# A change to a kernel

A Trainium2 kernel in Tile. Each change is traced through the code before it is run; then its result is given, and at the end why.

## The inputs

The reference program's inputs, by name, type and shape:

~~~text
x: float32 [4, 512, 512]
ctx_2048: float32 [4, 1024, 512]
mask_BxS2_bk0: bool [4, 1024]
g_xattn: float32 [2]
g_ffn: float32 [2]
L0_ffn_router_w: float32 [8, 512]
L0_ffn_wg: float32 [8, 512, 512]
L0_ffn_wu: float32 [8, 512, 512]
L0_ffn_wd: float32 [8, 512, 512]
L1_xattn_Wq: float32 [512, 512]
L1_xattn_bq: float32 [512]
L1_xattn_Wk: float32 [512, 512]
L1_xattn_bk: float32 [512]
L1_xattn_Wv: float32 [512, 512]
L1_xattn_bv: float32 [512]
L1_xattn_Wo: float32 [512, 512]
L1_xattn_bo: float32 [512]
L1_ffn_w1: float32 [8, 512, 2048]
L1_ffn_b1: float32 [8, 2048]
L1_ffn_w2: float32 [8, 2048, 512]
L1_ffn_b2: float32 [8, 512]
~~~

## The kernel

This version passes the check below. Parts that the changes do not touch are left out, as marked.

~~~python
from contextlib import ExitStack
import concourse.bass as bass
import concourse.tile as tile
from concourse import mybir
from concourse.masks import make_identity
from concourse._compat import with_exitstack
FP = mybir.dt.float32
BF = mybir.dt.bfloat16
F8 = mybir.dt.float8e4
U8 = mybir.dt.uint8
U32 = mybir.dt.uint32
AF = mybir.ActivationFunctionType
# ... lines 13 to 15 left out
P = 128
MAGIC = 12582912.0
NEG = -1.0e30
# ... lines 19 to 47 left out
):
    nc = tc.nc
    B, S, D = x.shape
    M = mem.shape[1]
    E = wgT.shape[0]
    F = w1.shape[2]
    NT = S // P
# ... lines 55 to 59 left out
    CAP = S // E
    HALF = 512
    def pool(stack, name, bufs=1, side=None, space=None):
# ... lines 63 to 81 left out
    xs = []
    for b in range(B):
        xt = xpool.tile([P, NT, D], FP, tag=f"x{b}", name=f"x{b}")
        xs.append(xt)
# ... lines 86 to 90 left out
    gate_f0, gate_f1 = gates[:, 2:3], gates[:, 3:4]
# ... lines 92 to 107 left out
    def ln_part(b, j, tag):
# ... lines 109 to 111 left out
        nc.vector.bn_stats(bn, xs[b][:, j, :])
        nc.vector.bn_aggr(mv_of[b][:, j, :], bn)
    def tables(var, w, tag):
        lv = stat.tile([P, w], FP, tag=f"lv{w}", name=f"lv_{tag}")
        nc.scalar.activation(lv, var, AF.Ln, bias=eps_c)
        r0 = stat.tile([P, w], FP, tag=f"r0{w}", name=f"r0_{tag}", bufs=4)
        nc.scalar.activation(r0, lv, AF.Exp, scale=-0.5)
# ... lines 119 to 139 left out
    def normalise(dst, b, j, mean, rstd):
        nc.vector.tensor_scalar(
            dst, xs[b][:, j, :], mean, rstd, ALU.subtract, ALU.mult
        )
    def evacuate(i, dst, src):
        if i % 2:
            nc.vector.tensor_copy(dst, src)
        else:
            nc.scalar.copy(dst, src)
    ET = mybir.EngineType
    NQ = B * NT
    NS = NQ + E - 1
    RW = 2 * D + 4
    ROOM = NQ * P
# ... lines 154 to 160 left out
    oh_all = sortp.tile([P, NQ, E], BF, tag="oh_all", name="oh_all")
    rank_all = sortp.tile([P, NQ], FP, tag="rank_all", name="rank_all")
# ... lines 163 to 165 left out
    pos = const.tile([P, NQ], U32, tag="pos", name="pos")
# ... lines 167 to 199 left out
    def place_of(n):
        return (n // NT + 1) % B, n % NT
    back_of = {}
    def fetch_row(back, b, j):
        t = ((b - 1) % B) * NT + j
# ... lines 205 to 209 left out
    def add_row(b, j, eng):
        xt = xs[b][:, j, :]
        eng.tensor_tensor(xt, xt, back_of.pop((b, j)), ALU.add)
    row_stats = {}
    def row_0(j):
        add_row(0, j, nc.vector)
        bn = stat.tile([P, 6], FP, tag="bn", name=f"bn_r_{j}")
        nc.vector.bn_stats(bn, xs[0][:, j, :])
# ... lines 218 to 226 left out
    def ln_tile(n, tag):
        b, j = place_of(n)
        bn = sst.tile([P, 6], FP, tag="bn", name=f"bn_{tag}_{n}")
        nc.vector.bn_stats(bn, xs[b][:, j, :])
# ... lines 231 to 235 left out
        nc.scalar.activation(lv, mv[:, 1:2], AF.Ln, bias=eps_t)
        r0 = sst.tile([P, 1], FP, tag="r01", name=f"r0_{tag}_{n}")
        nc.scalar.activation(r0, lv, AF.Exp, scale=-0.5)
# ... lines 239 to 245 left out
    def normalise_tile(dst, n, mv, rstd):
        b, j = place_of(n)
        nc.vector.tensor_scalar(
            dst, xs[b][:, j, :], mv[:, 0:1], rstd, ALU.subtract, ALU.mult
        )
    with ExitStack() as st:
        rawp = pool(st, "raw")
        wk = pool(st, "a_work", bufs=2)
# ... lines 254 to 259 left out
        scale0 = 1.0 / float(D) ** 0.5
# ... lines 261 to 265 left out
        def load_x(p):
            b = place_of(p * NT)[0]
            nc.sync.dma_start(out=xs[b], in_=x[b].rearrange("(t p) d -> p t d", p=P))
        def load_memT(p):
# ... lines 270 to 272 left out
            )
            nc.sync.dma_start(out=t, in_=memT[b].rearrange("(k p) m -> p k m", p=P))
            mk8 = wk.tile([P, M], U8, tag="mk8", name=f"mk8_{b}", bufs=1)
            nc.sync.dma_start(out=mk8, in_=mask[b : b + 1, :].to_broadcast([P, M]))
            mem_of[p] = [t, None, mk8, None, None]
        def load_first():
            b = place_of(0)[0]
            x_0 = x[b].rearrange("(t p) d -> p t d", p=P)
            memT_0 = memT[b].rearrange("(k p) m -> p k m", p=P)
            mem_0 = mem[b].rearrange("(c p) d -> p c d", p=P)
            mk8 = wk.tile([P, M], U8, tag="mk8", name=f"mk8_{b}", bufs=1)
            nc.scalar.dma_start(out=mk8, in_=mask[b : b + 1, :].to_broadcast([P, M]))
            t = memp.tile([P, NK, M], FP, tag="memT", name=f"memT_{b}", bufs=1)
            m = memp.tile([P, NM, D], FP, tag="mem", name=f"mem_{b}")
            nc.sync.dma_start(out=xs[b][:, 0, :], in_=x_0[:, 0, :])
            for h in range(M // HALF):
                for k in range(0, NK, 2):
                    nc.sync.dma_start(
                        out=t[:, k : k + 2, bass.ts(h, HALF)],
                        in_=memT_0[:, k : k + 2, bass.ts(h, HALF)],
                    )
                nc.sync.dma_start(
                    out=xs[b][:, 1 + 2 * h : min(3 + 2 * h, NT), :],
                    in_=x_0[:, 1 + 2 * h : min(3 + 2 * h, NT), :],
                )
            for c in range(0, NM, 4):
                nc.sync.dma_start(out=m[:, c : c + 4, :], in_=mem_0[:, c : c + 4, :])
            mem_of[0] = [t, m, mk8, None, None]
        def load_mem(p):
            b = place_of(p * NT)[0]
            t = memp.tile([P, NM, D], FP, tag="mem", name=f"mem_{b}")
            nc.sync.dma_start(out=t, in_=mem[b].rearrange("(c p) d -> p c d", p=P))
            mem_of[p][1] = t
# ... lines 306 to 312 stand in the diff
            nc.vector.tensor_reduce(valid, mem_of[p][2], AX.X, ALU.max)
            gv = sst.tile([P, 1], FP, tag="gv", name=f"gv_{p}")
            nc.vector.tensor_tensor(gv, valid, gate_x0, ALU.mult)
            mem_of[p][4] = gv
        def weight_load(q, eng=nc.sync):
            if q >= NWT:
                name, w = (("k", WkT), ("v", WvT), ("q", WqT), ("o", WoT))[q - NWT]
                t = w3_all[:, q % 4, :].rearrange("p (k o) -> p k o", k=NK)
                nc.sync.dma_start(out=t, in_=w.rearrange("(k p) o -> p k o", p=P))
                proj[name] = t
                return
            e, k = divmod(q, 3)
            raw = w3_all[:, q % 4, :]
            eng.dma_start(
                out=raw.rearrange("p (c f) -> p c f", c=NK),
                in_=(wgT, wuT, wdT)[k][e].rearrange("(c p) f -> p c f", p=P),
            )
            raw_of[q] = raw
        def weight_sum(q):
            asum = sst.tile([P, 1], FP, tag="asum", name=f"asum_{q}")
            junk = rawp.tile([P, NK * D], BF, tag="junk", name=f"junk_{q}", bufs=1)
            nc.scalar.activation(junk, raw_of[q], AF.Abs, accum_out=asum)
            asum_of[q] = asum
        def weight_scale(q):
            e, k = divmod(q, 3)
            tot = ps_1.tile([P, 512], FP, tag="tot", name=f"tot_{q}")
            nc.tensor.matmul(
                tot[:, 0:1], lhsT=ones, rhs=asum_of.pop(q), start=True, stop=True
            )
            m = wmean[:, k, e : e + 1]
            nc.vector.tensor_scalar(
                m, tot[:, 0:1], 1.0 / (D * D), Q_EPS, ALU.mult, ALU.max
            )
# ... lines 346 to 350 left out
        def weight_store(q):
            e, k = divmod(q, 3)
            t = rawp.tile([P, NK * D], F8, tag="tern", name=f"t_{q}", bufs=3)
            nc.scalar.activation(t, raw_of.pop(q), AF.Copy, bias=-MAGIC, saturate=False)
# ... lines 355 to 357 left out
        def prepare(n):
            mv, rstd = ln_tile(n, "a")
            xn = wk.tile([P, D], FP, tag="xn", name=f"a_xn_{n}")
            normalise_tile(xn, n, mv, rstd)
            xn_of[n] = xn
        def turn_x(n):
# ... lines 364 to 367 left out
            xnT = wk.tile([P, NK, P], FP, tag="xnT", name=f"a_xnT_{n}")
            nc.scalar.copy(xnT, tp)
# ... lines 370 to 381 left out
        def softmax(n):
            bias = mem_of[n // NT][3]
            pr = wk.tile([P, M], FP, tag="pr", name=f"a_pr_{n}")
            mx = sst.tile([P, 1], FP, tag="mx", name=f"a_mx_{n}")
            nc.vector.tensor_tensor_reduce(
                out=pr, in0=s_of.pop(n), in1=bias, scale=scale0, scalar=-3.0e38,
# ... lines 388 to 392 left out
            nc.scalar.activation(pr, pr, AF.Exp, bias=nmx, accum_out=rs)
            pr_of[n] = pr, rs
        def turn_p(n):
            pr = pr_of[n][0]
            prT = wk.tile([P, NM, P], FP, tag="prT", name=f"a_prT_{n}")
            for h in range(NM // 4):
# ... lines 399 to 401 left out
                nc.scalar.copy(prT[:, bass.ts(h, 4), :], tp)
# ... lines 403 to 414 left out
        def finish(n, o_ps):
            b, j = place_of(n)
            rr = sst.tile([P, 1], FP, tag="rr", name=f"a_rr_{n}")
            nc.vector.reciprocal(rr, pr_of.pop(n)[1])
            co = sst.tile([P, 1], FP, tag="co", name=f"a_co_{n}")
            nc.vector.tensor_tensor(co, rr, mem_of[n // NT][4], ALU.mult)
            nc.vector.scalar_tensor_tensor(
                xs[b][:, j, :], o_ps, co, xs[b][:, j, :], ALU.mult, ALU.add
            )
        def early_keys(ps, h, ks=range(NK)):
            for k in ks:
                nc.tensor.matmul(
                    ps[:, bass.ts(h, HALF)], lhsT=proj["k"][:, k, 0:P],
                    rhs=mem_of[B - 1][0][:, k, bass.ts(h, HALF)],
                    start=(k == 0), stop=(k == NK - 1),
                )
        route_of = {}
        def route_1(n):
            mv, rstd = ln_tile(n, "b")
            xn = wk.tile([P, D], FP, tag="bxn", name=f"b_xn_{n}")
            normalise_tile(xn, n, mv, rstd)
            am = sst.tile([P, 1], FP, tag="am", name=f"b_am_{n}")
            nc.vector.tensor_reduce(am, xn, AX.X, ALU.max, apply_absolute_value=True)
            route_of[n] = xn, am
        def route_2(n):
            xn, am = route_of[n]
            tp = ps_1.tile([P, NK, P], FP, tag="tpx", name=f"b_tp_{n}")
            for k in range(NK):
                nc.tensor.transpose(tp[:, k, :], xn[:, bass.ts(k, P)], ident)
            xnT = wk.tile([P, NK, P], FP, tag="bxnT", name=f"b_xnT_{n}", bufs=1)
            nc.scalar.copy(xnT, tp)
            amc = sst.tile([P, 1], FP, tag="amc", name=f"b_amc_{n}")
            nc.vector.tensor_scalar(amc, am, Q_EPS, None, ALU.max)
            ra = sst.tile([P, 1], FP, tag="ra", name=f"b_ra_{n}")
            nc.vector.reciprocal(ra, amc)
            sx = sst.tile([P, 1], FP, tag="sx", name=f"b_sx_{n}")
# ... lines 451 to 457 stand in the diff
            nc.gpsimd.tensor_scalar(rx, amc, 1.0 / 127.0, None, ALU.mult)
            nc.gpsimd.tensor_scalar(
                row[:, 2 * D : RW].bitcast(FP), rx, rx, rx, ALU.mult, ALU.mult
            )
            route_of[n] = xnT, row
        def route_3(n):
            xnT, row = route_of[n]
            lg_ps = ps_1.tile([P, 512], FP, tag="lg", name=f"b_lgp_{n}")
            for k in range(NK):
                nc.tensor.matmul(
                    lg_ps[:, 0:E], lhsT=xnT[:, k, :], rhs=rT[:, k, :],
                    start=(k == 0), stop=(k == NK - 1),
                )
            lg = sst.tile([P, E], FP, tag="lg", name=f"b_lg_{n}")
            nc.vector.tensor_copy(lg, lg_ps[:, 0:E])
            m8 = sst.tile([P, 8], FP, tag="m8", name=f"b_m8_{n}")
            nc.vector.max(m8, lg)
            i8 = sst.tile([P, 8], U32, tag="i8", name=f"b_i8_{n}")
            nc.vector.max_index(i8, m8, lg)
            idx = sst.tile([P, 1], FP, tag="idx", name=f"b_idx_{n}")
            nc.vector.tensor_copy(idx, i8[:, 0:1])
            nc.vector.tensor_scalar(oh_all[:, n, :], iota_e, idx, None, ALU.is_equal)
        def route_4(n):
            nonlocal oh_sum
            oh = oh_all[:, n, :]
            rk_ps = ps_1.tile([P, 512], FP, tag="lg", name=f"b_rkp_{n}")
            nc.tensor.matmul(
                rk_ps[:, 0:E], lhsT=earlier, rhs=oh, start=True, stop=(n == 0)
            )
            if n:
                nc.tensor.matmul(
                    rk_ps[:, 0:E], lhsT=ones_b, rhs=oh_sum, start=False, stop=True
                )
            if n == NQ - 1:
                cnt_ps = rk_ps[:, E : 2 * E]
                nc.tensor.matmul(cnt_ps, lhsT=ones_b, rhs=oh_sum, start=True, stop=False)
                nc.tensor.matmul(cnt_ps, lhsT=ones_b, rhs=oh, start=False, stop=True)
                nc.vector.tensor_copy(cnt, cnt_ps)
            else:
                total = sst.tile([P, E], BF, tag="oh_sum", name=f"b_ohsum_{n}")
                if n:
                    nc.gpsimd.tensor_tensor(total, oh_sum, oh, ALU.add)
                else:
                    nc.gpsimd.tensor_copy(total, oh)
                oh_sum = total
            mine = sst.tile([P, E], FP, tag="mine", name=f"b_mine_{n}")
            nc.vector.tensor_tensor(mine, rk_ps[:, 0:E], oh, ALU.mult)
            nc.vector.tensor_reduce(rank_all[:, n : n + 1], mine, AX.X, ALU.add)
            place = sst.tile([P, E], FP, tag="place", name=f"b_place_{n}")
            nc.vector.tensor_tensor(place, room_e, oh, ALU.mult)
            plc = sst.tile([P, 1], FP, tag="plc", name=f"b_plc_{n}")
            nc.vector.tensor_reduce(plc, place, AX.X, ALU.add)
            to = sst.tile([P, 1], U32, tag="to", name=f"b_to_{n}")
            nc.vector.tensor_tensor(to, plc, rank_all[:, n : n + 1], ALU.add)
            row = route_of.pop(n)[1]
            nc.gpsimd.indirect_dma_start(
                out=rows_d[:, :], out_offset=bass.IndirectOffsetOnAxis(ap=to[:, :], axis=0),
                in_=row[:, :], in_offset=None,
            )
        NWT = 3 * E
        def some_weights(h):
            q = h - 2
            if 0 <= q < NWT:
                weight_store(q)
            if 4 <= q + 4 < NWT + 4:
                weight_load(q + 4)
            if 0 <= q + 1 < NWT:
                weight_scale(q + 1)
            if 0 <= q + 2 < NWT:
                weight_sum(q + 2)
        load_first()
        nc.scalar.preload_act_table_set("natural_log_exp_and_others")
        prepare(0)
        set_mask(0)
        h = 0
        for n in range(-2, NQ):
            if 0 <= n < NQ:
                turn_p(n)
            if n >= 0:
                some_weights(h)
# ... lines 538 to 545 stand in the diff
                turn_x(n + 2)
            if n == -2:
                for q in range(4):
                    weight_load(q, nc.scalar)
                nc.scalar.activation(gates, graw, AF.Tanh)
                nc.scalar.preload_act_table_set("natural_log_exp_and_others")
            if n == -1:
                set_valid(0)
            if 0 <= n + 1 < NQ:
                softmax(n + 1)
            if n + 3 < NQ:
                prepare(n + 3)
            if n >= 0 and n % 4 != 3:
                some_weights(h)
                h += 1
            if n == NQ - 1:
                break
            if 0 <= n - 2 < NQ:
                route_3(n - 2)
            if 0 <= n < NQ:
# ... lines 566 to 571 stand in the diff
                load_mem((n + 5) // NT)
            if n >= 0 and (n + 4) % NT == 0 and n + 4 < NQ:
                set_mask((n + 4) // NT)
            if n >= 0 and (n + 3) % NT == 0 and n + 3 < NQ:
                set_valid((n + 3) // NT)
        n = NQ - 1
        def between(c):
            if c == 0:
                route_3(n - 2)
            elif c == 4:
                route_2(n - 1)
                route_4(n - 2)
            elif c == 5:
                route_3(n - 1)
        finish(n, readout(n, between))
        route_1(n)
        k0_ps = ps_s.tile([P, M], FP, tag="s", name="c_k_0")
        early_keys(k0_ps, 0)
        route_2(n)
        route_4(n - 1)
        early_keys(k0_ps, 1, range(0, 2))
        route_3(n)
        early_keys(k0_ps, 1, range(2, NK))
        route_4(n)
        kT_all = memp.tile([P, NK, M], FP, tag="mem", name="c_kT")
        v_all = memp.tile([P, NM, D], FP, tag="memT", name="c_v", bufs=1)
        acc_all = memp.tile([P, 4, 2, S], FP, tag="mem", name="c_acc")
        nc.scalar.activation(kT_all[:, 0, :], k0_ps, AF.Identity, bias=bk_t[:, 0:1])
    wk_t, wv_t, wq_t, wo_t = (proj[k] for k in "kvqo")
    memT_of = {0: mem_of[B - 1][0]}
    with ExitStack() as st:
        wk = pool(st, "b_work", bufs=2)
        wt_p = pool(st, "b_wt", bufs=3)
# ... lines 605 to 613 left out
        def keys_0(o, n, ps, ks=range(NK)):
# ... lines 615 to 620 left out
            if k == NK - 1:
                nc.scalar.activation(
                    kT_all[:, o, bass.ts(n, HALF)], ps, AF.Identity, bias=bk_t[:, o : o + 1]
                )
        def values_0(c, ps):
# ... lines 626 to 630 left out
            nc.scalar.copy(v_all[:, c, :], ps)
# ... lines 632 to 636 left out
        def fetch(i):
            row = wk.tile([P, RW], U8, tag="row", name=f"b_row_{i}", bufs=4)
# ... lines 639 to 699 left out
        def turn(src, tag, i, copy):
# ... lines 701 to 703 left out
            dst = wk.tile([P, NK, P], BF, tag=tag, name=f"b_{tag}_{i}")
            copy(dst, tp)
# ... lines 706 to 724 left out
        def square(i):
            r = wk.tile([P, D], FP, tag="r", name=f"b_r_{i}")
# ... lines 727 to 729 left out
        def gate(i):
            r = h_of[i]
            h = wk.tile([P, D], FP, tag="h", name=f"b_h_{i}", bufs=3)
# ... lines 733 to 745 left out
        def whole_1(i):
            h, kh = h_of[i]
            nc.scalar.activation(h, h, AF.Identity, bias=magic, scale=kh)
        def whole_2(i):
            h, _ = h_of.pop(i)
            hi = wk.tile([P, D], BF, tag="hi", name=f"b_hi_{i}", bufs=3)
# ... lines 752 to 762 left out
        def store_y(i):
            y = wk.tile([P, D], FP, tag="y", name=f"b_ys_{i}", bufs=3)
# ... lines 765 to 780 left out
        mine = small([P, NQ, E], "mine")
        nc.vector.tensor_tensor(
            mine, oh_all, off.unsqueeze(1).to_broadcast([P, NQ, E]), ALU.mult
        )
        posf = small([P, NQ], "posf")
        nc.vector.tensor_reduce(posf, mine, AX.X, ALU.add)
        nc.vector.tensor_tensor(pos, posf, rank_all, ALU.add)
        for i in range(-1, NS + 4):
# ... lines 789 to 803 left out
            if i + 1 < NS:
                row = row_of[i + 1][:, 0 : 2 * D].bitcast(BF)
                xT_of[i + 1] = turn(row, "xT", i + 1, nc.scalar.copy)
                if i == -1:
                    keys_0(1, 1, k_1b, range(2, NK))
            if hT is not None:
                down(i - 3, hT)
            if 0 <= i < NS:
                gate(i)
        keys_0(2, 0, bank("g0", "k_2a"))
        keys_0(2, 1, bank("g1", "k_2b"))
        for j in range(NT):
            back = wk.tile([P, D], FP, tag="y" if j < 3 else "h", name=f"b_back_{j}", bufs=3)
            fetch_row(back, 0, j)
        row_0(0)
        row_0(1)
        values_0(1, bank("y", "vp_1"))
        row_0(2)
        row_0(3)
        values_0(2, bank("g0", "vp_2"))
    sort_stack.close()
    with ExitStack() as st:
        big = pool(st, "c_big")
        wk = pool(st, "c_work", bufs=2)
        ps_s = ps_t = pool(st, "c_ps_r", bufs=7, space=PSUM)
        ps_o = pool(st, "c_ps_o", bufs=1, space=PSUM)
        scale1 = 1.0 / float(HD) ** 0.5
        EB = 9
        ET = mybir.EngineType
        st.enter_context(
            tc.manual_schedule(engines={ET.PE, ET.Activation, ET.DVE, ET.Pool})
        )
        NG = B * NK
# ... lines 837 to 842 stand in the diff
        for i in range(2):
            t = big.tile([P, NT, 4, HD], BF, tag=f"pc{i}", name=f"c_pc_{i}")
            nc.gpsimd.memset(t, 0.0)
            pieces.append(t)
        kT_of = {g: kT_all[:, g % NK, :] for g in range(NG)}
        qT_of, oT_of = {}, {}
        mxn_of, mT_of, e_of, acc_of, ou_of, rec_of = {}, {}, {}, {}, {}, {}
        stats_of, xn_of, xnT_of = {}, {}, {}
        o_bank = ps_o.tile([P, S], FP, tag="o", name="c_o")
        def load_memory(b):
            t = memc.tile([P, NK, M], FP, tag="memT", name=f"c_memT_{b}", bufs=1)
            nc.sync.dma_start(out=t, in_=memT[b].rearrange("(k p) m -> p k m", p=P))
            memT_of[b] = t
        def normalise_q(b, j, mean=None, rstd=None):
            if j == 0:
                xnT_of[b] = [
                    big.tile([P, 2, S], FP, tag="e", name=f"c_xnT_{b}_{i}", bufs=EB)
                    for i in range(2)
                ]
            xn_of[b, j] = wk.tile([P, D], FP, tag="xn", name=f"c_xn_{b}_{j}")
            if mean is None:
                mean, rstd = (v[:, j : j + 1] for v in stats_of[b])
            normalise(xn_of[b, j], b, j, mean, rstd)
        def turn_q(b, j):
            xn = xn_of.pop((b, j))
            tp = ps_s.tile([P, 4, P], FP, tag="s", name=f"c_tpx_{b}_{j}")
            for k in range(NK):
                nc.tensor.transpose(tp[:, k, :], xn[:, bass.ts(k, P)], ident)
            for i in range(2):
                evacuate(i, xnT_of[b][i][:, :, bass.ts(j, P)], tp[:, 2 * i : 2 * i + 2, :])
        def project_q(b):
            xnT = xnT_of.pop(b)
            for o in range(NK):
# ... lines 876 to 881 left out
                qT = big.tile([P, S], FP, tag="qT", name=f"c_qT_{b}_{o}", bufs=6)
# ... lines 883 to 889 left out
        def project_k(g, n, h=None):
# ... lines 891 to 901 left out
                return
            del open_of["k", g, n]
            nc.scalar.activation(
                kT_of[g][:, bass.ts(n, HALF)], ps, AF.Identity, bias=bk_t[:, o : o + 1]
            )
        def project_v(b, c, h=None):
            if h != 1:
                open_of["v", b, c] = ps_s.tile([P, 512], FP, tag="s", name=f"c_vp_{b}_{c}")
            ps = open_of["v", b, c]
            for k in part(h):
                nc.tensor.matmul(
                    ps, lhsT=memT_of[b][:, k, bass.ts(c, P)], rhs=wv_t[:, k, :],
                    start=(k == 0), stop=(k == NK - 1),
                )
            if h == 0:
                return
            del open_of["v", b, c]
            nc.scalar.copy(v_all[:, c, :], ps)
        def project_out(b):
            for j in range(NT):
                ps = ps_s.tile([P, 512], FP, tag="s", name=f"c_out_{b}_{j}")
                for o in range(NK):
                    nc.tensor.matmul(
                        ps, lhsT=oT_of[b * NK + o][:, bass.ts(j, P)], rhs=wo_t[:, o, :],
                        start=(o == 0), stop=(o == NK - 1),
                    )
                y = wk.tile([P, D], FP, tag="xn", name=f"c_y_{b}_{j}")
                nc.vector.tensor_tensor(y, ps, bo_t, ALU.add)
                nc.vector.scalar_tensor_tensor(
                    xs[b][:, j, :], y, gate_x1, xs[b][:, j, :], ALU.mult, ALU.add
                )
        def score_pairs(t):
            todo_t = todo_s = ()
# ... lines 935 to 941 stand in the diff
                jn, ph = divmod(ks, 2)
                j, n = divmod(jn, 2)
                if ks == 0:
                    mxn_of[gs] = stat.tile(
                        [P, NT, 4, 2], FP, tag="cmxn", name=f"c_mxn_{gs}"
                    )
                todo_s = (2 * ph, 2 * ph + 1)
            s_of, t_of = {}, {}
            for i in todo_s:
                r = slice(i * HD, (i + 1) * HD)
                s_of[i] = ps_s.tile([P, HALF], FP, tag="s", name=f"c_s_{u}_{i}")
                nc.tensor.matmul(
                    s_of[i], lhsT=qT_of[gs][r, bass.ts(j, P)],
                    rhs=kT_of[gs][r, bass.ts(n, HALF)], start=True, stop=True,
                )
            for i in todo_t:
                r = slice(i * HD, i * HD + 3)
                t_of[i] = ps_t.tile([P, S], FP, tag="s", name=f"c_t_{t}_{i}")
                nc.tensor.matmul(
                    t_of[i], lhsT=ones_bf[r, :], rhs=mT_of[g][r, :], start=True, stop=False
                )
            for i in todo_t:
                r = slice(i * HD, (i + 1) * HD)
                nc.tensor.matmul(
# ... lines 966 to 975 stand in the diff
                )
        def split_maxima(g):
            mxn, pc = mxn_of.pop(g), pieces[g % 2]
            mm = stat.tile([P, NT, 4], FP, tag="cmm", name=f"c_mm_{g}")
            nc.vector.tensor_reduce(mm, mxn, AX.X, ALU.max)
            nm = stat.tile([P, NT, 4], FP, tag="cnm", name=f"c_nm_{g}")
            nc.gpsimd.tensor_scalar(nm, mm, -1.0, None, ALU.mult)
            for i in range(3):
                nc.gpsimd.tensor_copy(pc[:, :, :, i], nm)
                if i < 2:
                    nc.gpsimd.tensor_tensor(nm, nm, pc[:, :, :, i], ALU.subtract)
        def turn_maxima(g):
            tp = ps_s.tile([P, NT, P], BF, tag="s", name=f"c_mtp_{g}")
            for j in range(NT):
                nc.tensor.transpose(
                    tp[:, j, :], pieces[g % 2][:, j].rearrange("p i d -> p (i d)"), ident_bf
                )
            mT = wk.tile([P, S], BF, tag="mT", name=f"c_mT_{g}")
            nc.scalar.copy(mT, tp.rearrange("p j q -> p (j q)"))
            mT_of[g] = mT
        def weigh(g, c, h):
            b, o = divmod(g, NK)
            hs = bass.ts(h, S // 2)
            for i in range(4):
                nc.tensor.matmul(
                    o_bank[i * HD : (i + 1) * HD, hs],
                    lhsT=v_all[:, c, bass.ts(o * 4 + i, HD)],
                    rhs=e_of[g * U + 2 * c + i // 2][:, i % 2, hs],
                    start=(c == 0 and h == 0), stop=(c == NM - 1 and h == 1),
                )
            if c == NM - 1 and h == 1:
                ou_of[g] = wk.tile([P, S], FP, tag="ou", name=f"c_ou_{g}", bufs=1)
                nc.scalar.copy(ou_of[g], o_bank)
        def last_odd(t):
            return (NG - 1) * U <= t < NG * U and t % 2
        def add_chunks(t):
            g, k = divmod(t, U)
            c, p = divmod(k, 2)
            if c % 4 == 0:
                return
            eng = nc.vector if last_odd(t) else nc.gpsimd
            if c % 4 == 1:
                acc = acc_all[:, (2 * (c // 4) + p) % 4]
                acc_of[g, c // 4, p] = acc
                eng.tensor_tensor(acc, e_of[t - 2], e_of[t], ALU.add)
# ... lines 1021 to 1026 stand in the diff
                nc.tensor.matmul(
                    ps[i * HD : (i + 1) * HD, :], lhsT=ones[:, 0:HD],
                    rhs=acc_of[g, h, i // 2][:, i % 2, :], start=True, stop=True,
# ... lines 1030 to 1040 stand in the diff
            if q == NT - 1:
                oT = big.tile([P, S], FP, tag="oT", name=f"c_oT_{g}", bufs=5)
# ... lines 1043 to 1049 stand in the diff
            nc.sync.dma_start(
                out=t[:, 1], in_=w1[0, :, 0:D].rearrange("(k p) f -> p k f", p=P)
            )
            xt = w3p.tile([P, NK, B, S], FP, tag="w3", name="d_xnT")
            return t[:, 0], t[:, 1], xt
        def normal_d(b, j, mean, rstd):
            xn = wk.tile([P, D], FP, tag="xn", name=f"d_xn_{b}_{j}")
            nc.vector.tensor_scalar(
                xn, xs[b][:, j, :], mean, rstd, ALU.subtract, ALU.mult
            )
            return xn
        def turn_d(pool_, tag, b, j, xn, eng):
            tp = pool_.tile([P, NK, P], FP, tag=tag, name=f"d_tp_{b}_{j}")
            for k in range(NK):
                nc.tensor.transpose(tp[:, k, :], xn[:, bass.ts(k, P)], ident)
            if eng is None:
                return tp
            leave_d(tp, b, j, eng)
        def leave_d(tp, b, j, eng):
            dst = d_xnT[:, :, b, bass.ts(j, P)]
            if eng is nc.scalar:
                nc.scalar.copy(dst, tp)
            else:
                nc.vector.tensor_copy(dst, tp)
        def ln_last(j):
            bn = stat.tile([P, 6], FP, tag="bn", name=f"bn_e_{j}")
            nc.vector.bn_stats(bn, xs[B - 1][:, j, :])
            mv = stat.tile([P, 2], FP, tag="mv1", name=f"mv_e_{j}", bufs=4)
            nc.vector.bn_aggr(mv, bn)
            return mv[:, 0:1], rsqrt(mv[:, 1:2], 1, f"e_{j}", nc.vector)
        def out_begin(j):
            ps = ps_s.tile([P, 512], FP, tag="s", name=f"c_out_{B - 1}_{j}")
            for o in range(NK - 1):
                nc.tensor.matmul(
                    ps, lhsT=oT_of[NG - NK + o][:, bass.ts(j, P)], rhs=wo_last[:, o, :],
# ... lines 1085 to 1087 left out
        def out_end(j):
            nc.tensor.matmul(
                out_of[j], lhsT=oT_of[NG - 1][:, bass.ts(j, P)], rhs=wo_last[:, NK - 1, :],
                start=False, stop=True,
            )
            xt = xs[B - 1][:, j, :]
            nc.vector.scalar_tensor_tensor(
                xt, out_of.pop(j), gate_x1, xt, ALU.mult, ALU.add
            )
        def divide_last(j, ps):
            q = bass.ts(j, P)
            g = NG - 1
            if j == 0:
                oT_of[g] = big.tile([P, S], FP, tag="oT", name=f"c_oT_{g}", bufs=5)
            rq = rec_of[g][:, q]
# ... lines 1103 to 1105 left out
        LEAD = AHEAD + 2
        early = {}
        for i, (f, args) in enumerate(
            [(project_v, (0, c)) for c in (5, 6, 7)] + [(project_k, (3, n)) for n in range(2)]
        ):
            for h in range(2):
                early[4 * i + 2 * h - AHEAD + 1] = (f, args, h)
# ... lines 1113 to 1115 left out
        normal_0(0)
        normal_0(1)
        turn_q(0, 0)
        project_v(0, 3)
        turn_q(0, 1)
        normal_0(2)
        normal_0(3)
        project_v(0, 4)
        turn_q(0, 2)
        turn_q(0, 3)
        bvx = big.tile([P, 2, S], FP, tag="e", name="c_bvx", bufs=EB)[:, 0, :].rearrange(
            "p (k q) -> p k q", k=NK
        )
        nc.gpsimd.tensor_copy(bvx, bv_t.unsqueeze(2).to_broadcast([P, NK, P]))
        ps = ps_s.tile([P, 512], FP, tag="s", name="c_bias")
        for k in range(NK):
            nc.tensor.matmul(
                ps, lhsT=bvx[:, k, :], rhs=wo_t[:, k, :], start=(k == 0), stop=(k == NK - 1)
            )
        nc.vector.tensor_tensor(bo_t, bo_t, ps, ALU.add)
        for t in range(-LEAD, NG * U + LAG):
            for j in range(NT):
                d = t + LEAD + NT + 1 - j
                if d % (NK * U) == 0 and 1 <= d // (NK * U) < B:
                    b = d // (NK * U)
                    normalise_q(b, j)
                d = t + LEAD + NT - j
                if d % (NK * U) == 0 and 1 <= d // (NK * U) < B:
                    turn_q(d // (NK * U), j)
            if (t + LEAD) % U == 0 and 0 <= t + LEAD < NG * U:
                g = (t + LEAD) // U
                if g % NK == 0:
                    project_q(g // NK)
# ... lines 1149 to 1155 stand in the diff
                )
            if 0 <= d < 12:
# ... lines 1158 to 1164 stand in the diff
                f(*args, h)
            for b, w, d in [(1, 4, t + LEAD)] + [(b, 8, t + 84 - b * NK * U) for b in (2, 3)]:
                if 0 <= d < 4 * w and d % w == 0:
                    back = wk.tile([P, D], FP, tag="xn", name=f"b_back_{b}_{d}")
                    fetch_row(back, b, d // w)
                if 0 <= d < 4 * w and d % w == w // 2 + 1:
                    add_row(b, d // w, nc.gpsimd)
                if w < d < 5 * w and d % w == 1:
# ... lines 1173 to 1178 stand in the diff
                add_chunks(t - 2)
            if (t + 5) % U == 0 and 0 <= (t + 5) // U < NG:
                split_maxima((t + 5) // U)
            if (t + 2) % U == 0 and 0 <= (t + 2) // U < NG:
                turn_maxima((t + 2) // U)
            if 0 <= t - LAG < NG * U:
                g, k = divmod(t - LAG, U)
# ... lines 1186 to 1198 stand in the diff
                if b < B:
                    load_memory(b)
            d = t - 24
            if d >= 0 and d % U < NT and d // U < NG - 1:
                divide(d // U, d % U)
            d = t - 29
            if 0 <= d < (NG - 1) * U and d % (NK * U) == (NK - 1) * U:
                project_out(d // (NK * U))
            if t == NG * U - 38:
                wo_last, w1_first, d_xnT = reuse_memory()
            for b, t0 in ((0, 104), (1, 168), (2, 210)):
                if t >= t0 and (t - t0) % 4 == 0 and t - t0 < 20:
                    j = (t - t0) // 4
                    if j < NT:
                        ln_part(b, j, "d")
                    else:
                        stats_of[b] = ln_stats(b, "d", nc.gpsimd)
            if t == 222:
                nc.vector.tensor_scalar(bo_t, bo_t, gate_x1, None, ALU.mult)
            d = t - (NG * U - NT)
            if 0 <= d < NT:
                xt = xs[B - 1][:, d, :]
                nc.gpsimd.tensor_tensor(xt, xt, bo_t, ALU.add)
        out_begin(0)
        ps = sum_chunks(NG - 1, 1)
        out_begin(1)
        divide_last(0, ps)
        divide_last(1, ps)
        out_end(0)
        xn = normal_d(B - 1, 0, *ln_last(0))
        out_begin(2)
        divide_last(2, ps)
        out_end(1)
        divide_last(3, ps)
        out_begin(3)
        turn_d(ps_s, "s", B - 1, 0, xn, nc.scalar)
# ... lines 1235 to 1237 left out
    with ExitStack() as st:
        wp = pool(st, "d_w", bufs=8)
        wk = pool(st, "d_work", bufs=2)
# ... lines 1241 to 1246 left out
        for j in range(1, NT):
            xn = normal_d(B - 1, j, *ln_last(j))
            turn_d(ps_t, "tp", B - 1, j, xn, (nc.vector, nc.scalar)[j % 2])
        for e in range(E):
            w1c, w2c = [], []
            for n in range(NW):
                if e == 0 and n == 0:
                    w1c.append(w1_first)
                    continue
                t = wp.tile([P, NK, FW], FP, tag="w", name=f"d_w1_{e}_{n}")
                nc.sync.dma_start(
                    out=t, in_=w1[e, :, bass.ts(n, FW)].rearrange("(k p) f -> p k f", p=P)
                )
                w1c.append(t)
            for n in range(NW):
                t = wp.tile([P, NF // NW, D], FP, tag="w", name=f"d_w2_{e}_{n}")
                nc.sync.dma_start(
                    out=t, in_=w2[e, bass.ts(n, FW), :].rearrange("(c p) d -> p c d", p=P)
                )
                w2c.append(t)
            b2_t = wk.tile([P, D], FP, tag="b2", name=f"d_b2_{e}")
            nc.gpsimd.dma_start(out=b2_t, in_=b2[e : e + 1, :].to_broadcast([P, D]))
            hT = wk.tile([P, NF, B * CAP], FP, tag="hT", name=f"d_hT_{e}")
            for f in range(NF):
                ps = ps_h.tile([P, 512], FP, tag="h", name=f"d_h_{e}_{f}")
                n, fo = divmod(f, NF // NW)
                for k in range(NK):
                    nc.tensor.matmul(
                        ps[:, 0 : B * CAP],
                        lhsT=w1c[n][:, k, bass.ts(fo, P)],
                        rhs=xnT[:, k, :, bass.ts(e, CAP)],
                        start=(k == 0), stop=(k == NK - 1),
                    )
                nc.scalar.activation(
                    hT[:, f, :], ps[:, 0 : B * CAP], AF.Gelu, bias=b1_t[:, e, f : f + 1]
                )
# ... lines 1283 to 1292 stand in the diff
                for o in ((slice(0, D // 2), slice(D // 2, D)) if last else (slice(0, D),)):
                    for f in range(NF):
                        n, fo = divmod(f, NF // NW)
                        nc.tensor.matmul(
# ... lines 1297 to 1302 stand in the diff
                            xs[b][rows, j, o], ps[i * CAP : (i + 1) * CAP, o], gate_f1[rows, :],
                            xs[b][rows, j, o], ALU.mult, ALU.add,
                        )
                        if r0 + CAP == P:
                            eng = nc.sync if e == E - 1 else nc.gpsimd
                            eng.dma_start(
                                out=out[b, bass.ts(j, P), o], in_=xs[b][:, j, o]
                            )
def kernel(**inputs):
    import numpy as np
    import concourse.bacc as bacc
    from concourse.bass_utils import run_bass_kernel_spmd
    a = {k: np.asarray(v) for k, v in inputs.items()}
    E, _, F = a["L1_ffn_w1"].shape
    arrays = {
        "x": a["x"],
        "mem": a["ctx_2048"],
        "memT": a["ctx_2048"].transpose(0, 2, 1),
        "mask": a["mask_BxS2_bk0"],
        "g_xattn": a["g_xattn"].reshape(1, -1),
        "g_ffn": a["g_ffn"].reshape(1, -1),
        "routerT": a["L0_ffn_router_w"].T,
        "wgT": a["L0_ffn_wg"].transpose(0, 2, 1),
        "wuT": a["L0_ffn_wu"].transpose(0, 2, 1),
        "wdT": a["L0_ffn_wd"].transpose(0, 2, 1),
        "WqT": a["L1_xattn_Wq"].T,
        "WkT": a["L1_xattn_Wk"].T,
        "WvT": a["L1_xattn_Wv"].T,
        "WoT": a["L1_xattn_Wo"].T,
        "bq": a["L1_xattn_bq"].reshape(-1, P).T,
        "bk": a["L1_xattn_bk"].reshape(-1, P).T,
        "bv": a["L1_xattn_bv"].reshape(-1, P).T,
        "bo": a["L1_xattn_bo"].reshape(1, -1),
# ... lines 1336 to 1351 left out
~~~

## The check

Each version is built for the chip and then run in the instruction-level simulator with its race detector on. The run must end, and the outputs must be finite and agree with the reference within bounds. A version can fail by a data race, a semaphore race, a deadlock, NaN or inf, wrong values, a read of memory that it has not written, or a refusal by the build. The simulator fills memory that was never written with NaN and refuses most reads of bytes that still belong to an earlier tile. Tile gives a tile its slot at its first write; tiles of one tag take their slots in the order in which the code first writes them, while other ready work may be reordered; a deadlock over slots is found when the kernel is built.

## Change 1, to the kernel above

~~~diff
--- before.py
+++ after.py
@@ -306,7 +306,7 @@
         def set_mask(p):
             mk8 = mem_of[p][2]
             bias = wk.tile([P, M], FP, tag="mbias", name=f"mbias_{p}")
-            nc.vector.tensor_scalar(bias, mk8, -1.0, -NEG / scale0, ALU.add, ALU.mult)
+            nc.gpsimd.tensor_scalar(bias, mk8, -1.0, -NEG / scale0, ALU.add, ALU.mult)
             mem_of[p][3] = bias
         def set_valid(p):
             valid = sst.tile([P, 1], FP, tag="valid", name=f"valid_{p}")
@@ -451,7 +451,7 @@
             nc.vector.tensor_scalar(sx, ra, 127.0, None, ALU.mult)
             row = wk.tile([P, RW], U8, tag="row", name=f"b_row_{n}", bufs=3)
             nc.vector.tensor_scalar(xn, xn, sx, MAGIC, ALU.mult, ALU.add)
-            nc.vector.tensor_scalar(
+            nc.gpsimd.tensor_scalar(
                 row[:, 0 : 2 * D].bitcast(BF), xn, -MAGIC, 127.0, ALU.add, ALU.min
             )
             rx = sst.tile([P, 1], FP, tag="rx", name=f"b_rx_{n}")
@@ -538,8 +538,6 @@
                 h += 1
             if 0 <= n - 1 < NQ:
                 route_1(n - 1)
-            if 0 <= n - 3 < NQ:
-                route_4(n - 3)
             if 0 <= n + 1 < NQ:
                 scores(n + 1)
             if n + 2 < NQ:
@@ -566,6 +564,8 @@
                 finish(n, readout(n))
             if 0 <= n - 1 < NQ:
                 route_2(n - 1)
+            if 0 <= n - 2 < NQ:
+                route_4(n - 2)
             if n >= -1 and (n + 5) % NT == 0 and n + 5 < NQ:
                 load_x((n + 5) // NT)
                 load_memT((n + 5) // NT)
@@ -837,6 +837,7 @@
         U = 16
         AHEAD = 21
         LAG = 4
+        T0 = NG * U - AHEAD + 1
         ones_bf = big.tile([P, P], BF, tag="ones_bf", name="c_ones_bf")
         nc.gpsimd.memset(ones_bf, 1.0)
         pieces = []
@@ -935,7 +936,7 @@
             if t >= 0 and t < NG * U:
                 g, k = divmod(t, U)
                 c, p = divmod(k, 2)
-                todo_t = (2 * p, 2 * p + 1)
+                todo_t = (2 * p, 2 * p + 1) if t < T0 else range(4)
             u = t + AHEAD
             if u < NG * U:
                 gs, ks = divmod(u, U)
@@ -966,10 +967,12 @@
                     t_of[i], lhsT=kT_of[g][r, bass.ts(c, P)], rhs=qT_of[g][r, :],
                     start=False, stop=True,
                 )
-            if todo_t:
-                e_of[t] = big.tile([P, 2, S], FP, tag="e", name=f"c_e_{t}", bufs=EB)
-            for i in todo_t:
-                nc.scalar.activation(e_of[t][:, i % 2, :], t_of[i], AF.Exp)
+            for n, i in enumerate(todo_t):
+                if n % 2 == 0:
+                    e_of[t + n // 2] = e_t = big.tile(
+                        [P, 2, S], FP, tag="e", name=f"c_e_{t + n // 2}", bufs=EB
+                    )
+                nc.scalar.activation(e_t[:, i % 2, :], t_of[i], AF.Exp)
             for i in todo_s:
                 nc.vector.tensor_reduce(
                     mxn_of[gs][:, j, i, n : n + 1], s_of[i], AX.X, ALU.max
@@ -1021,6 +1024,9 @@
             else:
                 acc = acc_of[g, c // 4, p]
                 eng.tensor_tensor(acc, acc, e_of[t], ALU.add)
+        def join_chunks(g, p):
+            acc = acc_of[g, 1, p]
+            nc.vector.tensor_tensor(acc, acc, acc_of[g, 0, p], ALU.add)
         def sum_chunks(g, h):
             ps = ps_s.tile([P, S], FP, tag="s", name=f"c_sum_{g}_{h}")
             for i in range(4):
@@ -1030,11 +1036,8 @@
                 )
             if h == 1 and g == NG - 1:
                 return ps
-            if h == 0:
-                rec_of[g] = wk.tile([P, S], FP, tag="rec", name=f"c_rec_{g}", bufs=1)
-                nc.scalar.copy(rec_of[g], ps)
-            else:
-                nc.vector.tensor_tensor(rec_of[g], rec_of[g], ps, ALU.add)
+            rec_of[g] = wk.tile([P, S], FP, tag="rec", name=f"c_rec_{g}", bufs=1)
+            nc.scalar.copy(rec_of[g], ps)
         def divide(g, q):
             rq = rec_of[g][:, bass.ts(q, P)]
             nc.vector.reciprocal(rq, rq)
@@ -1043,7 +1046,7 @@
                 nc.gpsimd.tensor_tensor(oT, ou_of.pop(g), rec_of[g], ALU.mult)
                 oT_of[g] = oT
         out_of, tp_of = {}, {}
-        T0 = NG * U - AHEAD + 1
+        R0 = NG * U - 33
         def reuse_memory():
             t = memc.tile([P, 2, NK, D], FP, tag="memT", name="c_wo_d_w", bufs=1)
             nc.sync.dma_start(out=t[:, 0], in_=WoT.rearrange("(k p) o -> p k o", p=P))
@@ -1149,7 +1152,7 @@
                 if g >= NK:
                     project_k(g, 0)
                     project_k(g, 1)
-            d = t - T0
+            d = t - R0
             if 2 <= d < 14:
                 leave_d(
                     tp_of.pop(d - 2), *divmod(d - 2, NT), (nc.vector, nc.scalar)[d % 2]
@@ -1158,7 +1161,7 @@
                 b, j = divmod(d, NT)
                 mean, rstd = stats_of[b]
                 xn_of[b, j] = normal_d(b, j, mean[:, j : j + 1], rstd[:, j : j + 1])
-            if t >= -AHEAD:
+            if t >= -AHEAD and (t < T0 or t % 2 == 0):
                 score_pairs(t)
             if t in early:
                 f, args, h = early[t]
@@ -1173,6 +1176,9 @@
                     ln_part(b, d // w - 1, "c")
                 if d == 4 * w + 3:
                     stats_of[b] = ln_stats(b, "c", nc.gpsimd)
+            d = t - U - 2
+            if d >= 0 and d % U < 2 and d // U < NG - 1:
+                join_chunks(d // U, d % U)
             if 0 <= t < NG * U and not last_odd(t):
                 add_chunks(t)
             if last_odd(t - 2):
@@ -1186,13 +1192,17 @@
                 if k == 0 and g % NK == 0 and g:
                     for c in range(NM):
                         project_v(g // NK, c)
-                weigh(g, k // 2, k % 2)
-            d = t - T0 - 1
+                if t < T0:
+                    weigh(g, k // 2, k % 2)
+                elif t % 2 == 0:
+                    weigh(g, k // 2, 0)
+                    weigh(g, k // 2, 1)
+            d = t - R0 - 1
             if 0 <= d < 12:
                 b, j = divmod(d, NT)
                 tp_of[d] = turn_d(ps_s, "s", b, j, xn_of.pop((b, j)), None)
             d = t - 2 * LAG
-            if 0 <= d < NG * U - 1 and d % 8 == 7:
+            if 0 <= d < NG * U - 1 and d % 8 == 7 and (d % U == 7) == (d // U == NG - 1):
                 sum_chunks(d // U, d % U // 8)
             if (t + LEAD) % (NK * U) == (NK - 1) * U and 0 <= t:
                 b = (t + LEAD) // (NK * U) + 1
@@ -1283,10 +1293,6 @@
             r0 = (e * CAP) % P
             j = (e * CAP) // P
             rows = slice(r0, r0 + CAP)
-            nc.vector.tensor_scalar(b2_t, b2_t, gate_f1, None, ALU.mult)
-            for b in range(B):
-                xt = xs[b][rows, j, :]
-                nc.vector.tensor_tensor(xt, xt, b2_t[rows, :], ALU.add)
             for half in range(B * CAP // P):
                 ps = ps_o.tile([P, D], FP, tag="o", name=f"d_o_{e}_{half}")
                 last = e == E - 1 and half == B * CAP // P - 1
@@ -1297,6 +1303,11 @@
                             ps[:, o], lhsT=hT[:, f, bass.ts(half, P)], rhs=w2c[n][:, fo, o],
                             start=(f == 0), stop=(f == NF - 1),
                         )
+                    if half == 0:
+                        nc.vector.tensor_scalar(b2_t, b2_t, gate_f1, None, ALU.mult)
+                        for b in range(B):
+                            xt = xs[b][rows, j, :]
+                            nc.vector.tensor_tensor(xt, xt, b2_t[rows, :], ALU.add)
                     for i in range(P // CAP):
                         b = half * (P // CAP) + i
                         nc.vector.scalar_tensor_tensor(
~~~

### Trace

1. The diff, hunk by hunk.
- `set_mask`: the `bias` write (tag `mbias`) moves from DVE to Pool; `mk8` is U8 in SBUF.
- `route_2`: the write of `row[:, 0 : 2 * D].bitcast(BF)` moves to Pool.
- Routing loop: `route_4(n - 3)` at the top of a trip becomes `route_4(n - 2)` after `route_2(n - 1)`; tags `lg`, `row`, `oh_sum`.
- `T0` is defined earlier; `R0 = NG * U - 33` is new.
- `score_pairs`: four heads per even t from `T0`; tags `s` (PSUM) and `e`; the exp loop becomes `for n, i in enumerate(todo_t)`.
- `join_chunks` is new; `sum_chunks` copies straight into `rec`.
- The `d_xnT` transposes move from `T0` to `R0`.
- `weigh` pairs its halves from `T0`; the `sum_chunks` condition changes.
- The `b2_t` scaling and adds move after the first half's matmuls.

2. Are the Pool operands legal? `bias`, `mk8`, `row`, `xn` are all SBUF tiles, and the Trainium skill (GPSIMD) only bars PSUM. `row` is written by Pool before the indirect DMA in `route_4`, with a tracked dependency. That closes.

3. `route_4`. On trip n, `route_3(n - 2)` writes `oh_all[:, n-2, :]` first, and `route_4(n - 2)` reads it afterwards. First call: n=2, `route_4(0)`. Last in-loop call: n=NQ-2, `route_4(NQ-4)`. Trip NQ-1 breaks before it; `between` then runs `route_4(n - 2)` = NQ-3, and the tail runs NQ-2 and NQ-1. Every index runs once. `row` was held until the following trip and is now popped sooner, so three slots suffice. The `lg` alternation is lg, rk, lg, rk as before.

4. Numbers for the attention part. Four k chunks of P (the `NK` layout), with b running to 3, give NG=16, U=16, NG*U=256, T0=236, R0=223, LEAD=23. Scores need `u = t + 21 < 256`, so the last is at t=234; none runs at t>=236. Four `t_of` tiles out of 7 slots then fit.

5. `e` pairs: at t=236, i=0,1 go to `e_of[236]` and i=2,3 to `e_of[237]`. `weigh` at t=236 handles 232 (c=4, both halves); t=235 handled 231 (c=3, h=1). The last is t=258, handling 254, c=7. At most about six `e` tiles wait for PE, with `EB = 9`. `add_chunks` for odd last-group t reads two trips later, inside that window. No slot cycle appears.

6. Is `d_xnT` written while its memory is still in use? `reuse_memory` runs at t=218. Its first write is the `leave_d` at t=225. Last uses of the projections: `project_q(3)` at t=169, `project_v` at t=196, `project_out(2)` at t=205, `project_k(15, ...)` at t=217. All precede 225. `stats_of[2]` is made at t=226, and `normal_d` for b=2 starts at t=231. Each `tp` is taken at 224+d and left at 225+d, before that trip's scores. This closes.

7. `join_chunks(g, p)` runs at t=16g+18+p. `add_chunks(16g+15)` is earlier. The next group overwrites `acc_all` index p at t=16g+18+p, but after the join in the same trip, so the tracked order protects it. `sum_chunks(g, 1)` at t=16g+23 reads indices 2 and 3, which the next group rewrites from t=16g+26. `divide` starts at 16g+24, after the copy to `rec`. For g=15 only h=0 is summed in the loop, at t=255; h=1 is in the tail. The halves are consistent.

8. The exp loop and its names. In `score_pairs`, `jn, ph = divmod(ks, 2)` and `j, n = divmod(jn, 2)` set `n` as the key half. It is used in `kT_of[gs][r, bass.ts(n, HALF)]`. Then come the new `for n, i in enumerate(todo_t):` and, after it, the reduction into `mxn_of[gs][:, j, i, n : n + 1]`. Does the enumeration change the index of the reduction? The loop binds the same local `n`, and no line between the two restores it.
 - t=-21 to -1: `todo_t = ()`, so the loop body does not run and `n` survives. u=0..20 is right, which covers group 0 and ks=0..4 of group 1.
 - t=0: u=21, gs=1, ks=5, jn=2, ph=1, j=1, n=0. Two heads in `todo_t` leave `n` at 1. The maxima for heads 2 and 3 of half 0 go to column 1.
 - t=1: ks=6, jn=3, n=1; right by chance, and it overwrites heads 0 and 1 of column 1 only. t=2 (ks=7) overwrites the misplaced values of heads 2 and 3.
 - t=3: ks=8, jn=4, j=2, n=0, again stored in column 1.
 - A middle group, say g=8: all sixteen steps run with t>=0, so column 0 is never written at all.
 - Last score, t=234: u=255, n=1; column 1 again.

9. Who else writes column 0? `mxn_of[gs]` is a fresh `cmxn` tile `[P, NT, 4, 2]` made at `ks == 0`, with no memset. The printed reduction is its only writer. For group 1, column 0 of j=1 heads 2,3 and of j=2,3 stays unwritten.

10. Who reads it? At t=11, (11+5)%16=0, `split_maxima(1)` executes `nc.vector.tensor_reduce(mm, mxn, AX.X, ALU.max)` over both columns. That includes bytes this tile never wrote: fresh memory or another tile's old contents, depending on the `stat` slot. The simulator refuses the latter; the former is NaN that would run through `mm`, `nm` and `pc`. The number of `stat` slots is in omitted lines, but either case is a read of unwritten bytes.

11. The b2 hunk: with half==0 the adds to `xs` come before the `scalar_tensor_tensor` on the same rows, and later halves see finished rows. `b2_t` is scaled once per e, provided the first half is not the split last one. Nothing here competes with step 8.

12. Weighing: Pool moves, routing order, pairing, joining and the early transposes all close. The rebound `n` is certain on every schedule, and first bites at `split_maxima(1)`, t=11. It is no race and no slot cycle. The forecast is a read of tile bytes never written, with NaN as the nearest alternative label.

Verdict before the run: it reads memory that it has not written, or goes out of bounds (chance of passing: 3 in 100).

### Result

The version read memory that it had not written, or went out of bounds.

~~~text
RuntimeError: Attempt to read data for sbuf tensor c_mxn_1_4650 (id: 1235) accessed memory that's partially uninitialized
~~~

## Trying a fix

Step 8 found this fault and steps 9 and 10 its reader: `c_mxn_1` in the message is group 1's `cmxn` tile, partly unwritten because the exp loop rebinds `n`. The enumeration needs its own name, so that the key half reaches the reduction unchanged.

~~~diff
--- before.py
+++ after.py
@@ -968,8 +968,8 @@
                     start=False, stop=True,
                 )
-            for n, i in enumerate(todo_t):
-                if n % 2 == 0:
-                    e_of[t + n // 2] = e_t = big.tile(
-                        [P, 2, S], FP, tag="e", name=f"c_e_{t + n // 2}", bufs=EB
+            for m, i in enumerate(todo_t):
+                if m % 2 == 0:
+                    e_of[t + m // 2] = e_t = big.tile(
+                        [P, 2, S], FP, tag="e", name=f"c_e_{t + m // 2}", bufs=EB
                     )
                 nc.scalar.activation(e_t[:, i % 2, :], t_of[i], AF.Exp)
~~~

With `m` for the enumeration, `n` again names the key half in the reduction, so both columns of every `cmxn` tile are written before `split_maxima`. `m` has no other use in `score_pairs` as printed. The patch adds no tile or slot. What remains is a fault the early stop hid: paired weighing from t=236, the joined sums or the moved transposes. Recounted, about six `e` tiles of nine and four score tiles of seven are needed there, so a second fault looks unlikely. Chance of passing: 91 in 100.

The patched version passed the check.

The run confirms that the counter's own name restores the column index and that no second fault stops the version in the simulator; the patched version was not run on a chip. The patch cures the fault and gives up nothing of the change: the four-head trips and both `e` tiles per even trip stay. No run tested the other hunks alone, so the pass proves none of them separately.

## Why change 1 failed

The rule is Python's: a `for` target rebinds the function's local of that name, and reads after the loop see the last value until the name is bound again. If the body never runs, the old value stays. The refusal of unwritten bytes comes from the check. Before the change the exp loop bound only `i`, so the key half survived until the reduction.

By the code a chip could be harmed (not run): half 0 maxima are lost, and leftover SBUF bytes enter the value that shifts the scores before `AF.Exp`. A large leftover can make every exponential underflow. The scores matmul itself uses the right `n`, since it comes before the loop.

The trace in hindsight. The forecast was right. Step 8 decided it by following `n` to the reduction; steps 9 and 10 found no other writer of column 0 and the read at t=11.

Step 10 errs in part: "the former is NaN that would run through `mm`, `nm` and `pc`". The run stopped at the read, so no NaN went on. Step 8 also says that t=1 "overwrites heads 0 and 1 of column 1"; at j=1 that is their first write, since t=-1 stored those heads in column 0. Step 7's "The next group overwrites `acc_all` index p at t=16g+18+p" fails for index 1 when the next group is 15: `last_odd` delays that add by two trips, which is only safer. The forecast depends on none of these.

Steps 4 to 7 took U=16 as printed and NG=16 with B inferred from a loop over `b` and NK from tile layouts. Step 3 took the three `row` slots from the printed `bufs=3`; the slot counts behind `lg` and `oh_sum` are left out. The pass of the patched version settles, for the simulator, the doubts about routing, pairing, joining and early transposes taken together.

To carry over. When a change adds or alters a loop variable inside a long function, look for the same name set earlier and read after the loop, and run the first trip in which the loop body executes at all.
